# A change to a kernel

A Trainium2 kernel in raw Bass. Each change is traced through the code before it is run; then its result is given, and at the end why.

## The kernel

This version passes the check below. Parts that the changes do not touch are left out, as marked.

~~~python
from contextlib import ExitStack
import concourse.bass as bass
from concourse import mybir
F32 = mybir.dt.float32
BF16 = mybir.dt.bfloat16
ALU = mybir.AluOpType
ACT = mybir.ActivationFunctionType
P = 128
L = 512
NS = 16
TAPS = 4
DTR = 8
HR = 8
CR = 4
LAG = 3
GQ = 4
NG = 8
SLOPE = 0.01
SIGMOID_ZERO = -44.0
EPS = 1e-5
def mamba_sdf_kernel(nc, x, w_in_t, conv_w_t, conv_b, ln_w, ln_b, w_xproj_t, w_dt_t, b_dt, a_log,
                     d_skip, w_out_t, sw1_t, sb1, sw2_t, sb2, sw3, sb3, mw1_t, mw1_pt, mb1, mw2_bd, mb2,
                     mw3_bd, mb3, mw4_bd, mb4, center, group_mean, ones_mean, ident, pick, points, out):
    B, _, N = x.shape
    T = N // L
    PAIRS = T // 2
    with ExitStack() as ctx:
        def sb(name, shape, dt=F32):
            return ctx.enter_context(nc.sbuf_tensor(name, shape, dt))
        def sem(name):
            return ctx.enter_context(nc.semaphore(name))
# ... lines 32 to 68 left out
        X = sb("X", [P, N])
# ... lines 70 to 77 left out
        cs = sb("cs", [P, 1])
        s1r = sb("s1r", [P, 64])
        b1r = sb("b1r", [64, 1])
        arena = sb("arena", [P, 56 * L])
        def over(k, n):
            return arena[:, k * L:(k + n) * L]
        def halves(k):
            return over(k, 2).rearrange("p (h l) -> p h l", h=2)
        H = over(0, 2 * HR).rearrange("p (n h l) -> p n h l", n=HR, h=2)
        ch = [halves(16 + 2 * i) for i in range(CR)]
        csb = [over(24 + i, 1) for i in range(CR)]
        dbu = [halves(28 + 2 * i) for i in range(2)]
        dA = [halves(32 + 2 * i) for i in range(2)]
        delta = [halves(36 + 2 * i) for i in range(2)]
        du = [halves(40 + 2 * i) for i in range(2)]
        u = [halves(44 + 2 * i) for i in range(2)]
        sz = [halves(48 + 2 * i) for i in range(2)]
        yo = halves(52)
        exz = halves(54)
        carried = sb("carried", [P, NS, 2])
        bc = [sb(f"bc{i}", [96, L], BF16) for i in range(2)]
        ln = sb("ln", [P, L])
# ... lines 100 to 114 left out
        ps = ctx.enter_context(nc.psum_tensor("ps", [P, 8, L], F32))
# ... lines 116 to 135 left out
        s_dt, s_ab, s_rl, s_ed, s_sp, s_del, s_du = sem("s_dt"), sem("s_abs_dt"), sem("s_relu_dt"), sem("s_exp_dt"), sem("s_log_dt"), sem("s_delta"), sem("s_delta_u")
        s_B, s_C, s_mulb, s_dA0, s_dA1 = sem("s_B_spread"), sem("s_C_spread"), sem("s_dBu"), sem("s_decay0"), sem("s_decay1")
        s_dA = [s_dA0, s_dA1]
        s_scan = [sem("s_scan0"), sem("s_scan1")]
        s_Ccp, s_ch, s_sum = sem("s_C_copied"), sem("s_Ch"), sem("s_summed")
        s_yv, s_gate, s_o, s_res, s_st1 = sem("s_y_out"), sem("s_gated"), sem("s_projected"), sem("s_residual"), sem("s_stats1")
# ... lines 142 to 155 left out
        dve_counts = {s_xn: 1, s_car: 1, s_xnf: 1, s_kz: 1, s_last: NS // 4, s_kc: 1, s_rest: 1, s_mid: 2, s_lo: 1,
                      s_del: 1, s_du: 1, s_mulb: NS, s_scan[0]: NS, s_scan[1]: NS, s_yv: 1, s_res: 1, s_st1: 1,
                      s_f1l: 1, s_f2l: 1, s_l1: NG, s_l2: NG, s_lim: 1, s_ob: 1}
        def chunk_zero(eng, counts):
            for s, n in counts.items():
                eng.sem_inc(s, n)
# ... lines 162 to 169 left out
        W_ALL = 16 * len(loads)
        XPARTS = 8
        def fresh(eng, value):
            return eng.snap(eng.to_reg(value))
        def plain(eng):
            eng.sem_inc(s_carry, 1)
        def walk(eng, b, chunk):
            for par in range(2):
                chunk(fresh(eng, b * T + (1 + par)), fresh(eng, b * PAIRS + 1), par, par * L, par, par == 0, False)
            with eng.Fori(1, PAIRS - 1) as j:
                for par in range(2):
                    chunk(fresh(eng, b * T + j * 2 + (1 + par)), fresh(eng, b * PAIRS + j + 1), j * 2 + par,
                          fresh(eng, j * (2 * L) + par * L), par, False, False)
            for par in range(2):
                i = T - 2 + par
                chunk(fresh(eng, b * T + (i + 1)), fresh(eng, b * PAIRS + PAIRS), i, i * L, par, False, par == 1)
        block = ctx.enter_context(nc.Block())
        @block.sync
        def _(sp):
            chunk_zero(sp, {s_out[0]: 16, s_out[1]: 16})
            for dst, src in loads:
                sp.dma_start(dst, src).then_inc(s_w, 16)
            with sp.Fori(0, B) as b:
                sp.wait_ge(s_ob, b * T + 1)
                for k in range(XPARTS):
                    w = N // XPARTS
                    sp.dma_start(X[:, k * w:(k + 1) * w], x[b, :, k * w:(k + 1) * w]).then_inc(s_x, 16)
                def chunk(t, pair, i, col, par, first, last):
                    sp.wait_ge(s_ob, t + 1)
                    sp.dma_start(out[b, :, bass.ds(col, L)], ob[par]).then_inc(s_out[par], 16)
                walk(sp, b, chunk)
            for par in range(2):
                sp.wait_ge(s_out[par], 16 * (B * PAIRS + 1))
        @block.tensor
        def _(pe):
# ... lines 205 to 209 left out
            def group_norm(k, weights, width):
                pe.wait_ge(s_mv, k + 1)
                mm(pp[:, 0, 0:1], gmean[:, :], mv[:, 0:1], start=True, stop=True).then_inc(s_gm, 1)
                pe.wait_ge(s_vd, k + 1)
                mm(pp[:, 1, 0:1], gmean[:, :], vd[:, :], start=True, stop=True).then_inc(s_gv, 1)
                pe.wait_ge(s_gs, k + 1)
                mm(ps[0:width, 7, 0:1], weights, gs[:, :], start=True, stop=True).then_inc(s_cs, 1)
            def prep(t, col):
                def center_it():
                    pe.wait_ge(s_rl, t)
                    mm(pp[:, 0, :], cen_r[:, :], X[:, bass.ds(col, L)], start=True, stop=True).then_inc(s_cen, 1)
                def variance():
                    pe.wait_ge(s_sq, t + 1)
                    mm(pp[:, 1, :], omean[:, :].to_broadcast([P, P]), ln[:, :], start=True, stop=True).then_inc(s_var, 1)
                def z(h, start=False):
                    pe.wait_ge(s_xnf, t + 1)
                    if not start:
                        pe.wait_ge(s_res, t - 1)
                    pe.wait_ge(s_zc, t * 2 + h)
                    mm(qp, w_z[:, h * P:(h + 1) * P], xnf[:, TAPS - 1:], start=True, stop=True).then_inc(s_z, 1)
                def conv(h, a):
                    if h == 0 and a == 0:
                        pe.wait_ge(s_xnf, t + 1)
                        pe.wait_ge(s_lv, t + 1)
                    for k in range(a, a + 2):
                        m = mm(pp[:, h, :], w_conv[:, k, h, :], xnf[:, k:k + L], start=k == 0, stop=k == TAPS - 1)
                    if a == 2:
                        m.then_inc(s_cv, 1)
                def xdbl():
                    pe.wait_ge(s_u, t + 1)
                    for h in range(2):
                        m = mm(pp[0:104, 0, :], w_xp[:, h, :], u_of(t)[:, h, :], start=h == 0, stop=h == 1)
                    m.then_inc(s_xd, 1)
                def step_size():
                    pe.wait_ge(s_dts, t + 1)
                    pe.wait_ge(s_rest, t + 1)
                    for h in range(2):
                        m = mm(pp[:, h, :], w_dt[96:104, h, :], dts[96:104, :], start=True, stop=True)
                    m.then_inc(s_dt, 1)
                return center_it, variance, z, conv, xdbl, step_size
            par_now = [0]
            def u_of(t):
                return u[par_now[0]]
            def spread_b(t, n, par):
                if n == 0:
                    pe.wait_ge(s_lo, t + 1)
                pe.wait_ge(s_mulb, t * NS + (n - 1))
                mm(B_ps[n % 2], pk[:, n:n + 1].to_broadcast([96, P]), bc[par][:, :], start=True, stop=True).then_inc(s_B, 1)
            def spread_c(t, n, par):
                pe.wait_ge(s_Ccp, t * NS + n)
                mm(C_ps, pk[:, NS + n:NS + n + 1].to_broadcast([96, P]), bc[par][:, :], start=True, stop=True).then_inc(s_C, 1)
            def add_state(t, n):
                if n == 0:
                    pe.wait_ge(s_yv, t)
                pe.wait_ge(s_ch, t * NS + (n + 1))
                for h in range(2):
                    m = mm(y_ps[:, h, :], idn[:, :], ch[n % CR][:, h, :], start=n == 0, stop=n == NS - 1)
                m.then_inc(s_sum, 1)
            def project_out(t, z_ahead):
                pe.wait_ge(s_gate, t + 1)
                pe.wait_ge(s_zc, t * 2 + (4 if z_ahead else 2))
                for h in range(2):
                    m = mm(qp, w_out[:, h, :], yo[:, h, :], start=h == 0, stop=h == 1)
                m.then_inc(s_o, 1)
            def layer0(t, pair, i, col, par, first, last):
                par_now[0] = 1 - par
                if not last:
                    cen_, var_, z_, conv_, xd_, dt_ = prep(t + 1, col + L)
                for n in range(NS):
                    if n + 2 < NS:
                        spread_b(t, n + 2, par)
                    elif not last:
                        spread_b(t + 1, n + 2 - NS, 1 - par)
                    if n + 1 < NS:
                        spread_c(t, n + 1, par)
                    elif not last:
                        spread_c(t + 1, 0, 1 - par)
                    if not last:
                        if n == 0:
                            cen_()
                        if n == 1:
                            var_()
                    if n < LAG:
                        if not first:
                            add_state(t - 1, NS - LAG + n)
                    elif n == 4:
                        add_state(t, 0)
                    elif n == 5:
                        add_state(t, 1)
                        add_state(t, 2)
                    elif n > 5:
                        add_state(t, n - LAG)
                    if n == 6 and not first:
                        project_out(t - 1, True)
                    if not last:
                        if 3 <= n <= 6:
                            conv_((n - 3) // 2, 2 * ((n - 3) % 2))
                        if n in (8, 9):
                            z_(n - 8)
                        if n == 11:
                            xd_()
                        if n == 12:
                            dt_()
            def layer0_start(t):
                par_now[0] = 0
                cen_, var_, z_, conv_, xd_, dt_ = prep(t, 0)
                cen_()
                var_()
                for h in range(2):
                    for a in (0, 2):
                        conv_(h, a)
                z_(0, True)
                xd_()
                z_(1, True)
                dt_()
                spread_b(t, 0, 0)
                spread_b(t, 1, 0)
                spread_c(t, 0, 0)
            def layer0_end(t):
                for n in range(NS - LAG, NS):
                    add_state(t, n)
                project_out(t, False)
            def features(t, col, par):
                def first_layer():
                    pe.wait_ge(s_g, t)
                    mm(f_ps[0:64], s1r[:, :], X[:, bass.ds(col, L)], start=True, stop=True).then_inc(s_f1, 1)
                def second_layer():
                    pe.wait_ge(s_f1l, t + 1)
                    plain(pe)
                    mm(f_ps[0:32], s2[:, :], f1, start=True, stop=True).then_inc(s_f2, 1)
                def third_layer():
                    pe.wait_ge(s_f2l, t + 1)
                    mm(f_ps, gw[:, :], f2, start=True, stop=True).then_inc(s_gp, 1)
                return first_layer, second_layer, third_layer
            def mm2(t, k):
                pe.wait_ge(s_l1, t * NG + (k + 1))
                for half in range(2):
                    pe.wait_ge(s_t2, t * (2 * NG) + (2 * k + half - 1))
                    for j in range(2):
                        q = 2 * half + j
                        m = mm(m2_ps[half][:, j, :], m2[:, :], t1[k % 4][:, q, :], start=True, stop=True)
                    m.then_inc(s_m2, 1)
            def mm3(t, k):
                pe.wait_ge(s_l2, t * NG + (k + 1))
                pe.wait_ge(s_t3, t * NG + k)
                for s in range(2):
                    for e in range(2):
                        m = mm(m3_ps[64 * e:64 * e + 64, s, :], m3[:, :], t2[k % 4][:, 2 * s + e, :],
                               start=True, stop=True)
                m.then_inc(s_m3, 1)
            def mm4(t, k):
                pe.wait_ge(s_l3, t * NG + (k + 1))
                if k == 1:
                    pe.wait_ge(s_lim, t)
                for quadrant in range(4):
                    m = mm(m4_ps[32 * quadrant:32 * quadrant + 32, :], m4[:, k // 2, :],
                           t3[(k - 1 + quadrant // 2) % 4][:, quadrant % 2, :], start=k == 1, stop=k == NG - 1)
                m.then_inc(s_m4, 1)
            def layer1(t, pair, i, col, par, first, last):
                f_a, f_b, f_c = features(t + 1, col + L, 1 - par)
                for k in range(NG):
                    mm2(t, k)
                    if k >= 2:
                        mm3(t, k - 2)
                    elif not first:
                        mm3(t - 1, NG - 2 + k)
                    if k in (5, 7):
                        mm4(t, k - 4)
                    if k in (1, 3) and not first:
                        mm4(t - 1, NG - 4 + k)
                    if not last:
                        if k == 0:
                            f_a()
                        if k == 2:
                            f_b()
                        if k == 4:
                            f_c()
# ... lines 387 to 406 left out
        def _(act):
            A = nc.scalar.activation
# ... lines 409 to 412 left out
            def group_norm(k):
                act.wait_ge(s_gv, k + 1)
                A(lnv[:, :], pp[:, 1, 0:1], ACT.Ln, bias=epsc[:, :]).then_inc(s_lnv, 1)
                act.wait_ge(s_lnv, k + 1)
                A(gr[:, :], lnv[:, :], ACT.Exp, scale=-0.5).then_inc(s_gr, 1)
            def prep(t, start=False):
                def square():
                    act.wait_ge(s_cen, t + 1)
                    act.wait_ge(s_lo, t)
                    act.wait_ge(s_dt, t)
                    A(ln[:, :], pp[:, 0, :], ACT.Square, bias=cs[:, :]).then_inc(s_sq, 1)
                def rstd():
                    act.wait_ge(s_var, t + 1)
                    A(ln[:, :], pp[:, 1, :], ACT.Ln, bias=epsc[:, :]).then_inc(s_lv, 1)
                    act.wait_ge(s_lv, t + 1)
                    A(ln[:, :], ln[:, :], ACT.Exp, scale=-0.5).then_inc(s_rs, 1)
                def exp_of(v, limited, exp):
                    act.wait_ge(limited, t + 1)
                    A(v, v, ACT.Exp, scale=-1.0).then_inc(exp, 1)
                def log_of(v, exp, log):
                    act.wait_ge(exp, t + 1)
                    A(v, v, ACT.Ln, bias=1.0).then_inc(log, 1)
                def sigmoid_of(v, log, done):
                    act.wait_ge(log, t + 1)
                    A(v, v, ACT.Exp, scale=-1.0).then_inc(done, 1)
                def copy_z(par, h):
                    act.wait_ge(s_z, t * 2 + (h + 1))
                    if not start:
                        act.wait_ge(s_gate, t - 1)
                    A(sz[par][:, h, :], qp, ACT.Copy).then_inc(s_zc, 1)
                def copy_conv(par, h):
                    act.wait_ge(s_cv, t * 2 + (h + 1))
                    A(u[par][:, h, :], pp[:, h, :], ACT.Identity, bias=cb[:, h:h + 1]).then_inc(s_cc, 1)
                def sigmoid_z(step):
                    if step == 0:
                        exp_of(exz, s_kz, s_ez)
                    if step == 1:
                        log_of(exz, s_ez, s_lz)
                    if step == 2:
                        sigmoid_of(exz, s_lz, s_rz)
                def sigmoid_c(step):
                    if step == 0:
                        exp_of(ex[:, :, :], s_kc, s_ec)
                    if step == 1:
                        log_of(ex[:, :, :], s_ec, s_lc)
                    if step == 2:
                        sigmoid_of(ex[:, :, :], s_lc, s_rc)
                def parts(par):
                    act.wait_ge(s_xd, t + 1)
                    A(bc[par][:, :], pp[0:96, 0, :], ACT.Copy).then_inc(s_hi, 1)
                    act.wait_ge(s_dt, t)
                    A(dts[96:104, :], pp[96:104, 0, :], ACT.Copy).then_inc(s_dts, 1)
# ... lines 465 to 476 left out
                def softplus():
                    act.wait_ge(s_ab, t + 1)
                    A(ex[:, :, :], ex[:, :, :], ACT.Exp, scale=-1.0).then_inc(s_ed, 1)
                    act.wait_ge(s_ed, t + 1)
                    A(ex[:, :, :], ex[:, :, :], ACT.Ln, bias=1.0).then_inc(s_sp, 1)
                return square, rstd, copy_conv, sigmoid_c, copy_z, sigmoid_z, parts, linear_parts, softplus
            def decay(t, n, par):
                if n == 0:
                    act.wait_ge(s_del, t + 1)
                for h in range(2):
                    act.wait_ge(s_scan[h], t * NS + (n - 1))
                    A(dA[n % 2][:, h, :], delta[par][:, h, :], ACT.Exp, scale=a_neg[:, h, n:n + 1]).then_inc(s_dA[h], 1)
            def copy_c(t, n):
                act.wait_ge(s_C, t * NS + (n + 1))
                act.wait_ge(s_ch, t * NS + (n + 1 - CR))
                A(csb[n % CR], C_ps, ACT.Copy).then_inc(s_Ccp, 1)
            def layer0(t, pair, i, col, par, first, last):
                sq_, rs_, cc_, ec_, zc_, ez_, parts_, lp_, sp_ = prep(t + 1)
                for n in range(NS):
                    if n + 1 < NS:
                        decay(t, n + 1, par)
                        copy_c(t, n + 1)
                    elif not last:
                        decay(t + 1, 0, 1 - par)
                        copy_c(t + 1, 0)
                    if not last:
                        if n == 0:
                            sq_()
                        if n == 1:
                            rs_()
                        if n in (5, 6):
                            cc_(1 - par, n - 5)
                        if n in (7, 8, 9):
                            ec_(n - 7)
                        if n in (8, 9):
                            zc_(1 - par, n - 8)
                        if n in (10, 11, 14):
                            ez_({10: 0, 11: 1, 14: 2}[n])
                        if n == 11:
                            parts_(1 - par)
                        if n == 12:
                            lp_(1 - par)
                        if n == 13:
                            sp_()
            def features(t, par):
                def first_layer():
                    act.wait_ge(s_f1, t + 1)
                    act.wait_ge(s_f2, t)
                    A(f1, f_ps[0:64], ACT.Identity, bias=b1r[:, :]).then_inc(s_f1a, 1)
                def second_layer():
                    act.wait_ge(s_f2, t + 1)
                    act.wait_ge(s_gp, t)
                    A(f2, f_ps[0:32], ACT.Identity, bias=bs2[:, :]).then_inc(s_f2a, 1)
                def third_layer():
                    act.wait_ge(s_gp, t + 1)
                    A(g[par], f_ps, ACT.Copy).then_inc(s_g, 1)
                return first_layer, second_layer, third_layer
            def bias1(t, k, par):
                if k == 0:
                    act.wait_ge(s_g, t + 1)
                act.wait_ge(s_m2, t * (2 * NG) + 2 * (k - 3))
                for q in range(GQ - 2):
                    m = A(t1[k % 4][:, q, :], g[par], ACT.Identity, bias=ptb[:, GQ * k + q:GQ * k + q + 1])
                m.then_inc(s_t1, 1)
            def bias2(t, k, half):
                act.wait_ge(s_m2, t * (2 * NG) + (2 * k + half + 1))
                if half == 0:
                    act.wait_ge(s_m3, t * NG + (k - 3))
                A(t2[k % 4][:, 2 * half:2 * half + 2, :], m2_ps[half], ACT.Identity, bias=bm2[:, :]).then_inc(s_t2, 1)
            def bias3(t, k):
                act.wait_ge(s_m3, t * NG + (k + 1))
                act.wait_ge(s_m4, t * (NG // 2) + (k // 2 - 1))
                act.wait_ge(s_l3, t * NG + (k - 1))
                A(t3[k % 4], m3_ps, ACT.Relu, bias=bm3s[:, 1:2], scale=1 - SLOPE)
                A(t3s[k % 2], m3_ps, ACT.Identity, bias=bm3s[:, 0:1], scale=SLOPE).then_inc(s_t3, 1)
            def sdf(t):
                act.wait_ge(s_lim, t + 1)
                A(sg, sg, ACT.Exp, scale=-1.0).then_inc(s_e, 1)
                act.wait_ge(s_e, t + 1)
                A(sg, sg, ACT.Ln, bias=1.0).then_inc(s_le, 1)
                act.wait_ge(s_le, t + 1)
                A(sg, sg, ACT.Exp, scale=-1.0).then_inc(s_sg, 1)
            def layer1(t, pair, i, col, par, first, last):
                f_a, f_b, f_c = features(t + 1, 1 - par)
                for k in range(NG):
                    bias2(t, k, 0)
                    nxt = (t, k + 2, par) if k + 2 < NG else (t + 1, k + 2 - NG, 1 - par)
                    ahead = k + 2 < NG or not last
                    if ahead:
                        bias1(*nxt)
                    bias2(t, k, 1)
                    if k >= 2:
                        bias3(t, k - 2)
                    elif not first:
                        bias3(t - 1, NG - 2 + k)
                    if k == 5 and not first:
                        sdf(t - 1)
                    if not last:
                        if k == 0:
                            f_a()
                        if k == 2:
                            f_b()
                        if k == 4:
                            f_c()
            act.wait_ge(s_dve0, 1)
            with act.Fori(0, B) as b:
# ... lines 583 to 598 left out
                    ez_(step)
                decay(t0, 0, 0)
                copy_c(t0, 0)
                walk(act, b, layer0)
                group_norm(b * 2 + 1)
                act.wait_ge(s_nb, b * 2 + 2)
                t1st = fresh(act, b * T + 1)
# ... lines 606 to 615 left out
        def _(pool):
            chunk_zero(pool, pool_counts)
            def gate(t, par):
                pool.wait_ge(s_yv, t + 1)
                pool.wait_ge(s_sz, t + 1)
                nc.gpsimd.tensor_tensor(yo, yo, sz[par], ALU.mult).then_inc(s_gate, 1)
            def times_c(t, n):
                pool.wait_ge(s_Ccp, t * NS + (n + 1))
                pool.wait_ge(s_scan[0], t * NS + (n + 1))
                pool.wait_ge(s_scan[1], t * NS + (n + 1))
                pool.wait_ge(s_sum, t * NS + (n + 1 - CR))
                c = csb[n % CR].rearrange("p (o l) -> p o l", o=1).to_broadcast([P, 2, L])
                nc.gpsimd.tensor_tensor(ch[n % CR], H[:, n % HR, :, :], c, ALU.mult).then_inc(s_ch, 1)
            def silu_c(t, par):
                pool.wait_ge(s_rc, t + 1)
                nc.gpsimd.tensor_tensor(u[par], u[par], ex[:, :, :], ALU.mult).then_inc(s_u, 1)
            def silu_z(t, par):
                pool.wait_ge(s_rz, t + 1)
                nc.gpsimd.tensor_tensor(sz[par], sz[par], exz, ALU.mult).then_inc(s_sz, 1)
            def layer0(t, pair, i, col, par, first, last):
                for n in range(NS):
                    if n == 9 and not last:
                        silu_c(t + 1, 1 - par)
                    times_c(t, n)
                    if n == 14 and not last:
                        silu_z(t + 1, 1 - par)
                    if n == 3 and not first:
                        gate(t - 1, 1 - par)
            def bias1_last(t, k, par):
                if k == 0:
                    pool.wait_ge(s_g, t + 1)
                pool.wait_ge(s_m2, t * (2 * NG) + 2 * (k - 3))
                q = GQ * k + GQ - 2
                features = g[par].rearrange("p (o l) -> p o l", o=1).to_broadcast([P, 2, L])
                quads = ptb[:, q:q + 2].rearrange("p (q o) -> p q o", o=1).to_broadcast([P, 2, L])
                nc.gpsimd.tensor_tensor(t1[k % 4][:, GQ - 2:, :], features, quads, ALU.add).then_inc(s_t1p, 1)
            def leaky3(t, k):
                pool.wait_ge(s_t3, t * NG + (k + 1))
                nc.gpsimd.tensor_tensor(t3[k % 4], t3[k % 4], t3s[k % 2], ALU.add).then_inc(s_l3, 1)
            def layer1(t, pair, i, col, par, first, last):
                for k in range(NG):
                    if k + 2 < NG:
                        bias1_last(t, k + 2, par)
                    elif not last:
                        bias1_last(t + 1, k + 2 - NG, 1 - par)
                    if k >= 2:
                        leaky3(t, k - 2)
                    elif not first:
                        leaky3(t - 1, NG - 2 + k)
# ... lines 665 to 678 left out
        def _(dve):
            V = nc.vector
# ... lines 681 to 695 left out
            def group_norm(k):
                plain(dve)
                V.bn_aggr(mv[:, :], stats[:, :, :]).then_inc(s_mv, 1)
                dve.wait_ge(s_gm, k + 1)
                dve.wait_ge(s_mv, k + 1)
                V.tensor_tensor(dev[:, :], mv[:, 0:1], pp[:, 0, 0:1], ALU.subtract).then_inc(s_dev, 1)
                dve.wait_ge(s_dev, k + 1)
                V.scalar_tensor_tensor(out=vd[:, :], in0=dev[:, :], scalar=dev[:, :], in1=mv[:, 1:2],
                                       op0=ALU.mult, op1=ALU.add).then_inc(s_vd, 1)
                dve.wait_ge(s_gr, k + 1)
                V.scalar_tensor_tensor(out=gs[:, :], in0=pp[:, 0, 0:1], scalar=-1.0, in1=gr[:, :],
                                       op0=ALU.mult, op1=ALU.mult).then_inc(s_gs, 1)
                dve.wait_ge(s_cs, k + 1)
            def prep(t):
                def normed():
                    dve.wait_ge(s_rs, t + 1)
                    V.scalar_tensor_tensor(out=ln[:, :], in0=pp[:, 0, :], scalar=cs[:, :], in1=ln[:, :],
                                           op0=ALU.add, op1=ALU.mult).then_inc(s_xn, 1)
                def affine(carry):
                    dve.wait_ge(s_cv, t * 2)
                    dve.wait_ge(s_z, t * 2)
                    if carry:
                        V.tensor_copy(xnf[:, 0:TAPS - 1], xnf[:, L:L + TAPS - 1]).then_inc(s_car, 1)
                    else:
                        V.memset(xnf[:, 0:TAPS - 1], 0.0).then_inc(s_car, 1)
                    dve.wait_ge(s_car, t + 1)
                    dve.wait_ge(s_xn, t + 1)
                    V.tensor_scalar(xnf[:, TAPS - 1:], ln[:, :], lnw[:, :], lnb[:, :], ALU.mult, ALU.add).then_inc(s_xnf, 1)
                def limit_c(par):
                    dve.wait_ge(s_cc, t * 2 + 2)
                    V.tensor_scalar(ex[:, :, :], u[par], SIGMOID_ZERO, None, ALU.max).then_inc(s_kc, 1)
                def limit_z(par):
                    dve.wait_ge(s_zc, t * 2 + 2)
                    dve.wait_ge(s_sz, t)
                    V.tensor_scalar(exz, sz[par], SIGMOID_ZERO, None, ALU.max).then_inc(s_kz, 1)
                def parts(par):
                    dve.wait_ge(s_hi, t + 1)
                    dve.wait_ge(s_xnf, t + 1)
                    dve.wait_ge(s_u, t + 1)
                    V.tensor_tensor(ln[0:96, :], pp[0:96, 0, :], bc[par][:, :], ALU.subtract).then_inc(s_rest, 1)
                    dve.wait_ge(s_rest, t + 1)
                    V.tensor_copy(bc[par][32:64, :], ln[32:64, :]).then_inc(s_mid, 1)
                    V.tensor_copy(mid, ln[64:96, :]).then_inc(s_mid, 1)
                    dve.wait_ge(s_mid, t * 2 + 2)
                    V.tensor_tensor(bc[par][64:96, :], ln[64:96, :], mid, ALU.subtract).then_inc(s_lo, 1)
                def steps(par):
                    dve.wait_ge(s_sp, t + 1)
                    dve.wait_ge(s_rl, t + 1)
                    V.tensor_tensor(delta[par], delta[par], ex[:, :, :], ALU.add).then_inc(s_del, 1)
                    dve.wait_ge(s_del, t + 1)
                    V.tensor_tensor(du[par], delta[par], u[par], ALU.mult).then_inc(s_du, 1)
                return normed, affine, limit_c, limit_z, parts, steps
            def times_b(t, n, par):
                dve.wait_ge(s_B, t * NS + (n + 1))
                dve.wait_ge(s_scan[1], t * NS + (n - 1))
                if n == 0:
                    dve.wait_ge(s_du, t + 1)
                bb = B_ps[n % 2].rearrange("p (o l) -> p o l", o=1).to_broadcast([P, 2, L])
                V.tensor_tensor(dbu[n % 2], du[par], bb, ALU.mult).then_inc(s_mulb, 1)
            def keep_last(t, n, first):
                if n == 0 and first:
                    dve.sem_inc(s_last, 1)
                    return
                dve.wait_ge(s_scan[0], t * NS + n)
                dve.wait_ge(s_scan[1], t * NS + n)
                m, k = (n - 4) % NS, (n - 4) % HR
                V.tensor_copy(carried[:, m:m + 4, :], H[:, k:k + 4, :, L - 1]).then_inc(s_last, 1)
            def scan(t, n):
                dve.wait_ge(s_mulb, t * NS + (n + 1))
                dve.wait_ge(s_ch, t * NS + (n + 1 - HR))
                dve.wait_ge(s_last, t * (NS // 4) + n // 4)
                for h in range(2):
                    dve.wait_ge(s_dA[h], t * NS + (n + 1))
                    V.tensor_tensor_scan(H[:, n % HR, h, :], dA[n % 2][:, h, :], dbu[n % 2][:, h, :],
                                         carried[:, n, h:h + 1], ALU.mult, ALU.add).then_inc(s_scan[h], 1)
            def y_out(t, par):
                dve.wait_ge(s_sum, t * NS + NS)
                dve.wait_ge(s_o, t)
                for h in range(2):
                    m = V.scalar_tensor_tensor(out=yo[:, h, :], in0=u[par][:, h, :], scalar=dsk[:, h:h + 1],
                                               in1=y_ps[:, h, :], op0=ALU.mult, op1=ALU.add)
                m.then_inc(s_yv, 1)
            def residual(t, col, i):
                xc = X[:, bass.ds(col, L)]
                st = stats[:, bass.ds(i, 1), :].rearrange("p o s -> p (o s)")
                dve.wait_ge(s_o, t + 1)
                V.tensor_tensor(xc, xc, qp, ALU.add).then_inc(s_res, 1)
                dve.wait_ge(s_res, t + 1)
                plain(dve)
                V.bn_stats(st, xc).then_inc(s_st1, 1)
            def layer0(t, pair, i, col, par, first, last):
                n_, a_, lc_, lz_, pa_, st_ = prep(t + 1)
                for n in range(NS):
                    if n + 1 < NS:
                        times_b(t, n + 1, par)
                    elif not last:
                        times_b(t + 1, 0, 1 - par)
                    if n % 4 == 0:
                        keep_last(t, n, first)
                    scan(t, n)
                    if n == 3 and not first:
                        y_out(t - 1, 1 - par)
                    if n == 7 and not first:
                        residual(t - 1, col - L, i - 1)
                    if not last:
                        if n == 2:
                            n_()
                            a_(True)
                        if n == 6:
                            lc_(1 - par)
                        if n == 9:
                            lz_(1 - par)
                        if n == 11:
                            pa_(1 - par)
                        if n == 14:
                            st_(1 - par)
            def leaky(ap, s):
                V.scalar_tensor_tensor(out=ap, in0=ap, scalar=SLOPE, in1=ap, op0=ALU.mult, op1=ALU.max).then_inc(s, 1)
            def features(t):
                def first_layer():
                    dve.wait_ge(s_f1a, t + 1)
                    leaky(f1, s_f1l)
                def second_layer():
                    dve.wait_ge(s_f2a, t + 1)
                    leaky(f2, s_f2l)
                return first_layer, second_layer
            def flat(ap):
                return ap.rearrange("p k l -> p (k l)")
            def leaky1(t, k):
                dve.wait_ge(s_t1, t * NG + (k + 1))
                dve.wait_ge(s_t1p, t * NG + (k + 1))
                leaky(flat(t1[k % 4]), s_l1)
            def leaky2(t, k):
                dve.wait_ge(s_t2, t * (2 * NG) + (2 * k + 2))
                leaky(flat(t2[k % 4]), s_l2)
            def limit(t):
                dve.wait_ge(s_m4, t * (NG // 2) + NG // 2)
                dve.wait_ge(s_ob, t)
                V.tensor_scalar(sg, m4_ps, bm4[:, :], SIGMOID_ZERO, ALU.add, ALU.max).then_inc(s_lim, 1)
            def sdf(t, col, par):
                dve.wait_ge(s_sg, t + 1)
                V.tensor_tensor(ob[par], sg, X[:, bass.ds(col, L)], ALU.add).then_inc(s_ob, 1)
            def layer1(t, pair, i, col, par, first, last):
                f_a, f_b = features(t + 1)
                for k in range(NG):
                    if k + 1 < NG:
                        leaky1(t, k + 1)
                    elif not last:
                        leaky1(t + 1, 0)
                    leaky2(t, k)
                    if k == 4 and not first:
                        limit(t - 1)
                    if k == 6 and not first:
                        if par == 1:
                            dve.wait_ge(s_out[0], pair * 16)
                        else:
                            dve.wait_ge(s_out[1], (pair - 1) * 16)
                        sdf(t - 1, col - L, 1 - par)
                    if not last:
                        if k == 1:
                            f_a()
                        if k == 3:
                            f_b()
            with dve.Fori(0, B) as b:
                t0 = fresh(dve, b * T + 1)
                dve.wait_ge(s_x, (b + 1) * (16 * XPARTS))
                for par in range(2):
                    dve.wait_ge(s_out[par], b * (16 * PAIRS) + 16)
                plain(dve)
                with dve.Fori(0, T) as i:
                    V.bn_stats(stats[:, bass.ds(i, 1), :].rearrange("p o s -> p (o s)"), X[:, bass.ds(i * L, L)]).then_inc(s_st, 1)
                dve.wait_ge(s_st, (b + 1) * T)
                group_norm(b * 2)
                V.tensor_scalar(cen_r[:, :], cen[:, :], gr[:, :], None, ALU.mult).then_inc(s_agg, 1)
                V.tensor_copy(cs[:, :], ps[:, 7, 0:1]).then_inc(s_h0, 1)
                V.memset(carried[:, :, :], 0.0).then_inc(s_h0, 1)
# ... lines 872 to 902 left out
def kernel(**inputs):
# ... lines 904 to 911 left out
    def halves(a):
        return np.ascontiguousarray(a.reshape(2, P, -1).transpose(1, 0, 2))
    def col(a):
        return np.ascontiguousarray(a.reshape(-1, 1))
# ... lines 916 to 940 left out
    arrays = dict(
# ... lines 942 to 954 left out
        mw1_t=np.tile(mw1[:, :16].T, (1, 4)), mw1_pt=col(np.tile(mw1[:, 16], 4)), mb1=col(np.tile(q["L1_conv_mb1"], 4)),
        mw2_bd=mw2_bd, mb2=col(np.tile(q["L1_conv_mb2"], 4)), mw3_bd=mw3_bd, mb3=col(np.tile(q["L1_conv_mb3"], 8)),
        mw4_bd=mw4_bd, mb4=col(np.tile(q["L1_conv_mb4"], P)),
# ... lines 958 to 961 left out
    for name, a in arrays.items():
        a = np.ascontiguousarray(a)
        feed["in_" + name] = a
        args.append(nc.dram_tensor("in_" + name, a.shape, mb.dt.from_np(a.dtype), kind="ExternalInput").ap())
    out = nc.dram_tensor("out", (B, C, Hh * Ww), mb.dt.float32, kind="ExternalOutput").ap()
# ... lines 967 to 970 left out
~~~

## The check

Each version is built for the chip and then run in the instruction-level simulator with its race detector on. The run must end, and the outputs must be finite and agree with the reference within bounds. A version can fail by a data race, a semaphore race, a deadlock, NaN or inf, wrong values, a read of memory that it has not written, or a refusal by the build. The simulator fills memory that was never written with NaN and refuses most reads of bytes that still belong to an earlier tile.

## Change 1, to the kernel above

~~~diff
--- before.py
+++ after.py
@@ -12,7 +12,8 @@
 DTR = 8
 HR = 8
 CR = 4
-LAG = 3
+SUMS_BEFORE = {0: (14,), 1: (15,)}
+SUMS = {4: (0,), 5: (1,), 6: (2,), 7: (3,), 8: (4,), 9: (5, 6), 10: (7,), 11: (8,), 12: (9,), 13: (10, 11), 14: (12,), 15: (13,)}
 GQ = 4
 NG = 8
 SLOPE = 0.01
@@ -78,7 +79,7 @@
         cs = sb("cs", [P, 1])
         s1r = sb("s1r", [P, 64])
         b1r = sb("b1r", [64, 1])
-        arena = sb("arena", [P, 56 * L])
+        arena = sb("arena", [P, 58 * L])
         def over(k, n):
             return arena[:, k * L:(k + n) * L]
         def halves(k):
@@ -86,14 +87,14 @@
         H = over(0, 2 * HR).rearrange("p (n h l) -> p n h l", n=HR, h=2)
         ch = [halves(16 + 2 * i) for i in range(CR)]
         csb = [over(24 + i, 1) for i in range(CR)]
-        dbu = [halves(28 + 2 * i) for i in range(2)]
-        dA = [halves(32 + 2 * i) for i in range(2)]
-        delta = [halves(36 + 2 * i) for i in range(2)]
-        du = [halves(40 + 2 * i) for i in range(2)]
-        u = [halves(44 + 2 * i) for i in range(2)]
-        sz = [halves(48 + 2 * i) for i in range(2)]
-        yo = halves(52)
-        exz = halves(54)
+        dbu = [halves(28 + 2 * i) for i in range(4)]
+        dA = [halves(36 + 2 * i) for i in range(2)]
+        delta = [halves(40 + 2 * i) for i in range(2)]
+        du = halves(44)
+        u = [halves(46 + 2 * i) for i in range(2)]
+        sz = [halves(50 + 2 * i) for i in range(2)]
+        yo = halves(54)
+        exz = halves(56)
         carried = sb("carried", [P, NS, 2])
         bc = [sb(f"bc{i}", [96, L], BF16) for i in range(2)]
         ln = sb("ln", [P, L])
@@ -175,14 +176,14 @@
             eng.sem_inc(s_carry, 1)
         def walk(eng, b, chunk):
             for par in range(2):
-                chunk(fresh(eng, b * T + (1 + par)), fresh(eng, b * PAIRS + 1), par, par * L, par, par == 0, False)
+                chunk(fresh(eng, b * T + (1 + par)), fresh(eng, b * PAIRS + 1), par, par * L, par, par == 0, 2)
             with eng.Fori(1, PAIRS - 1) as j:
                 for par in range(2):
                     chunk(fresh(eng, b * T + j * 2 + (1 + par)), fresh(eng, b * PAIRS + j + 1), j * 2 + par,
-                          fresh(eng, j * (2 * L) + par * L), par, False, False)
+                          fresh(eng, j * (2 * L) + par * L), par, False, 2)
             for par in range(2):
                 i = T - 2 + par
-                chunk(fresh(eng, b * T + (i + 1)), fresh(eng, b * PAIRS + PAIRS), i, i * L, par, False, par == 1)
+                chunk(fresh(eng, b * T + (i + 1)), fresh(eng, b * PAIRS + PAIRS), i, i * L, par, False, 1 - par)
         block = ctx.enter_context(nc.Block())
         @block.sync
         def _(sp):
@@ -194,7 +195,7 @@
                 for k in range(XPARTS):
                     w = N // XPARTS
                     sp.dma_start(X[:, k * w:(k + 1) * w], x[b, :, k * w:(k + 1) * w]).then_inc(s_x, 16)
-                def chunk(t, pair, i, col, par, first, last):
+                def chunk(t, pair, i, col, par, first, ahead):
                     sp.wait_ge(s_ob, t + 1)
                     sp.dma_start(out[b, :, bass.ds(col, L)], ob[par]).then_inc(s_out[par], 16)
                 walk(sp, b, chunk)
@@ -271,45 +272,41 @@
                 for h in range(2):
                     m = mm(qp, w_out[:, h, :], yo[:, h, :], start=h == 0, stop=h == 1)
                 m.then_inc(s_o, 1)
-            def layer0(t, pair, i, col, par, first, last):
+            def layer0(t, pair, i, col, par, first, ahead):
                 par_now[0] = 1 - par
-                if not last:
+                if ahead:
                     cen_, var_, z_, conv_, xd_, dt_ = prep(t + 1, col + L)
+                if ahead == 2:
+                    next_cen = prep(t + 2, col + 2 * L)[0]
                 for n in range(NS):
                     if n + 2 < NS:
                         spread_b(t, n + 2, par)
-                    elif not last:
+                    elif ahead:
                         spread_b(t + 1, n + 2 - NS, 1 - par)
                     if n + 1 < NS:
                         spread_c(t, n + 1, par)
-                    elif not last:
+                    elif ahead:
                         spread_c(t + 1, 0, 1 - par)
-                    if not last:
-                        if n == 0:
-                            cen_()
-                        if n == 1:
-                            var_()
-                    if n < LAG:
-                        if not first:
-                            add_state(t - 1, NS - LAG + n)
-                    elif n == 4:
-                        add_state(t, 0)
-                    elif n == 5:
-                        add_state(t, 1)
-                        add_state(t, 2)
-                    elif n > 5:
-                        add_state(t, n - LAG)
+                    if n == 0 and ahead:
+                        var_()
+                    if not first:
+                        for k in SUMS_BEFORE.get(n, ()):
+                            add_state(t - 1, k)
+                    for k in SUMS.get(n, ()):
+                        add_state(t, k)
                     if n == 6 and not first:
                         project_out(t - 1, True)
-                    if not last:
-                        if 3 <= n <= 6:
-                            conv_((n - 3) // 2, 2 * ((n - 3) % 2))
-                        if n in (8, 9):
-                            z_(n - 8)
-                        if n == 11:
+                    if ahead:
+                        if 2 <= n <= 5:
+                            conv_((n - 2) // 2, 2 * (n % 2))
+                        if n in (7, 9):
+                            z_((n - 7) // 2)
+                        if n == 10:
                             xd_()
                         if n == 12:
                             dt_()
+                    if n == NS - 1 and ahead == 2:
+                        next_cen()
             def layer0_start(t):
                 par_now[0] = 0
                 cen_, var_, z_, conv_, xd_, dt_ = prep(t, 0)
@@ -325,8 +322,9 @@
                 spread_b(t, 0, 0)
                 spread_b(t, 1, 0)
                 spread_c(t, 0, 0)
+                prep(t + 1, L)[0]()
             def layer0_end(t):
-                for n in range(NS - LAG, NS):
+                for n in (14, 15):
                     add_state(t, n)
                 project_out(t, False)
             def features(t, col, par):
@@ -365,7 +363,7 @@
                     m = mm(m4_ps[32 * quadrant:32 * quadrant + 32, :], m4[:, k // 2, :],
                            t3[(k - 1 + quadrant // 2) % 4][:, quadrant % 2, :], start=k == 1, stop=k == NG - 1)
                 m.then_inc(s_m4, 1)
-            def layer1(t, pair, i, col, par, first, last):
+            def layer1(t, pair, i, col, par, first, ahead):
                 f_a, f_b, f_c = features(t + 1, col + L, 1 - par)
                 for k in range(NG):
                     mm2(t, k)
@@ -377,7 +375,7 @@
                         mm4(t, k - 4)
                     if k in (1, 3) and not first:
                         mm4(t - 1, NG - 4 + k)
-                    if not last:
+                    if ahead:
                         if k == 0:
                             f_a()
                         if k == 2:
@@ -442,6 +440,8 @@
                     A(sz[par][:, h, :], qp, ACT.Copy).then_inc(s_zc, 1)
                 def copy_conv(par, h):
                     act.wait_ge(s_cv, t * 2 + (h + 1))
+                    if not start and h == 0:
+                        act.wait_ge(s_yv, t - 1)
                     A(u[par][:, h, :], pp[:, h, :], ACT.Identity, bias=cb[:, h:h + 1]).then_inc(s_cc, 1)
                 def sigmoid_z(step):
                     if step == 0:
@@ -490,34 +490,37 @@
                 act.wait_ge(s_C, t * NS + (n + 1))
                 act.wait_ge(s_ch, t * NS + (n + 1 - CR))
                 A(csb[n % CR], C_ps, ACT.Copy).then_inc(s_Ccp, 1)
-            def layer0(t, pair, i, col, par, first, last):
+            def layer0(t, pair, i, col, par, first, ahead):
                 sq_, rs_, cc_, ec_, zc_, ez_, parts_, lp_, sp_ = prep(t + 1)
+                next_sq = prep(t + 2)[0]
                 for n in range(NS):
                     if n + 1 < NS:
                         decay(t, n + 1, par)
                         copy_c(t, n + 1)
-                    elif not last:
+                    elif ahead:
                         decay(t + 1, 0, 1 - par)
                         copy_c(t + 1, 0)
-                    if not last:
+                    if ahead:
                         if n == 0:
-                            sq_()
-                        if n == 1:
                             rs_()
-                        if n in (5, 6):
-                            cc_(1 - par, n - 5)
-                        if n in (7, 8, 9):
+                        if n in (4, 6):
+                            cc_(1 - par, (n - 4) // 2)
+                        if n in (7, 8):
                             ec_(n - 7)
+                        if n == 8:
+                            ec_(2)
                         if n in (8, 9):
                             zc_(1 - par, n - 8)
-                        if n in (10, 11, 14):
-                            ez_({10: 0, 11: 1, 14: 2}[n])
-                        if n == 11:
+                        if n in (11, 12, 14):
+                            ez_({11: 0, 12: 1, 14: 2}[n])
+                        if n == 10:
                             parts_(1 - par)
                         if n == 12:
                             lp_(1 - par)
                         if n == 13:
                             sp_()
+                    if n == NS - 1 and ahead == 2:
+                        next_sq()
             def features(t, par):
                 def first_layer():
                     act.wait_ge(s_f1, t + 1)
@@ -556,12 +559,12 @@
                 A(sg, sg, ACT.Ln, bias=1.0).then_inc(s_le, 1)
                 act.wait_ge(s_le, t + 1)
                 A(sg, sg, ACT.Exp, scale=-1.0).then_inc(s_sg, 1)
-            def layer1(t, pair, i, col, par, first, last):
+            def layer1(t, pair, i, col, par, first, ahead):
                 f_a, f_b, f_c = features(t + 1, 1 - par)
                 for k in range(NG):
                     bias2(t, k, 0)
                     nxt = (t, k + 2, par) if k + 2 < NG else (t + 1, k + 2 - NG, 1 - par)
-                    ahead = k + 2 < NG or not last
+                    ahead = k + 2 < NG or ahead > 0
                     if ahead:
                         bias1(*nxt)
                     bias2(t, k, 1)
@@ -571,7 +574,7 @@
                         bias3(t - 1, NG - 2 + k)
                     if k == 5 and not first:
                         sdf(t - 1)
-                    if not last:
+                    if ahead:
                         if k == 0:
                             f_a()
                         if k == 2:
@@ -599,6 +602,7 @@
                     ez_(step)
                 decay(t0, 0, 0)
                 copy_c(t0, 0)
+                prep(t0 + 1)[0]()
                 walk(act, b, layer0)
                 group_norm(b * 2 + 1)
                 act.wait_ge(s_nb, b * 2 + 2)
@@ -632,12 +636,12 @@
             def silu_z(t, par):
                 pool.wait_ge(s_rz, t + 1)
                 nc.gpsimd.tensor_tensor(sz[par], sz[par], exz, ALU.mult).then_inc(s_sz, 1)
-            def layer0(t, pair, i, col, par, first, last):
+            def layer0(t, pair, i, col, par, first, ahead):
                 for n in range(NS):
-                    if n == 9 and not last:
+                    if n == 9 and ahead:
                         silu_c(t + 1, 1 - par)
                     times_c(t, n)
-                    if n == 14 and not last:
+                    if n == 14 and ahead:
                         silu_z(t + 1, 1 - par)
                     if n == 3 and not first:
                         gate(t - 1, 1 - par)
@@ -652,11 +656,11 @@
             def leaky3(t, k):
                 pool.wait_ge(s_t3, t * NG + (k + 1))
                 nc.gpsimd.tensor_tensor(t3[k % 4], t3[k % 4], t3s[k % 2], ALU.add).then_inc(s_l3, 1)
-            def layer1(t, pair, i, col, par, first, last):
+            def layer1(t, pair, i, col, par, first, ahead):
                 for k in range(NG):
                     if k + 2 < NG:
                         bias1_last(t, k + 2, par)
-                    elif not last:
+                    elif ahead:
                         bias1_last(t + 1, k + 2 - NG, 1 - par)
                     if k >= 2:
                         leaky3(t, k - 2)
@@ -743,15 +747,16 @@
                     dve.wait_ge(s_rl, t + 1)
                     V.tensor_tensor(delta[par], delta[par], ex[:, :, :], ALU.add).then_inc(s_del, 1)
                     dve.wait_ge(s_del, t + 1)
-                    V.tensor_tensor(du[par], delta[par], u[par], ALU.mult).then_inc(s_du, 1)
+                    dve.wait_ge(s_mulb, t * NS)
+                    V.tensor_tensor(du, delta[par], u[par], ALU.mult).then_inc(s_du, 1)
                 return normed, affine, limit_c, limit_z, parts, steps
             def times_b(t, n, par):
                 dve.wait_ge(s_B, t * NS + (n + 1))
-                dve.wait_ge(s_scan[1], t * NS + (n - 1))
+                dve.wait_ge(s_scan[1], t * NS + (n - 3))
                 if n == 0:
                     dve.wait_ge(s_du, t + 1)
                 bb = B_ps[n % 2].rearrange("p (o l) -> p o l", o=1).to_broadcast([P, 2, L])
-                V.tensor_tensor(dbu[n % 2], du[par], bb, ALU.mult).then_inc(s_mulb, 1)
+                V.tensor_tensor(dbu[n % 4], du, bb, ALU.mult).then_inc(s_mulb, 1)
             def keep_last(t, n, first):
                 if n == 0 and first:
                     dve.sem_inc(s_last, 1)
@@ -766,7 +771,7 @@
                 dve.wait_ge(s_last, t * (NS // 4) + n // 4)
                 for h in range(2):
                     dve.wait_ge(s_dA[h], t * NS + (n + 1))
-                    V.tensor_tensor_scan(H[:, n % HR, h, :], dA[n % 2][:, h, :], dbu[n % 2][:, h, :],
+                    V.tensor_tensor_scan(H[:, n % HR, h, :], dA[n % 2][:, h, :], dbu[n % 4][:, h, :],
                                          carried[:, n, h:h + 1], ALU.mult, ALU.add).then_inc(s_scan[h], 1)
             def y_out(t, par):
                 dve.wait_ge(s_sum, t * NS + NS)
@@ -783,27 +788,27 @@
                 dve.wait_ge(s_res, t + 1)
                 plain(dve)
                 V.bn_stats(st, xc).then_inc(s_st1, 1)
-            def layer0(t, pair, i, col, par, first, last):
+            def layer0(t, pair, i, col, par, first, ahead):
                 n_, a_, lc_, lz_, pa_, st_ = prep(t + 1)
                 for n in range(NS):
                     if n + 1 < NS:
                         times_b(t, n + 1, par)
-                    elif not last:
+                    elif ahead:
                         times_b(t + 1, 0, 1 - par)
                     if n % 4 == 0:
                         keep_last(t, n, first)
                     scan(t, n)
-                    if n == 3 and not first:
+                    if n == 2 and not first:
                         y_out(t - 1, 1 - par)
                     if n == 7 and not first:
                         residual(t - 1, col - L, i - 1)
-                    if not last:
-                        if n == 2:
+                    if ahead:
+                        if n == 1:
                             n_()
                             a_(True)
-                        if n == 6:
+                        if n == 7:
                             lc_(1 - par)
-                        if n == 9:
+                        if n == 10:
                             lz_(1 - par)
                         if n == 11:
                             pa_(1 - par)
@@ -835,12 +840,12 @@
             def sdf(t, col, par):
                 dve.wait_ge(s_sg, t + 1)
                 V.tensor_tensor(ob[par], sg, X[:, bass.ds(col, L)], ALU.add).then_inc(s_ob, 1)
-            def layer1(t, pair, i, col, par, first, last):
+            def layer1(t, pair, i, col, par, first, ahead):
                 f_a, f_b = features(t + 1)
                 for k in range(NG):
                     if k + 1 < NG:
                         leaky1(t, k + 1)
-                    elif not last:
+                    elif ahead:
                         leaky1(t + 1, 0)
                     leaky2(t, k)
                     if k == 4 and not first:
@@ -851,7 +856,7 @@
                         else:
                             dve.wait_ge(s_out[1], (pair - 1) * 16)
                         sdf(t - 1, col - L, 1 - par)
-                    if not last:
+                    if ahead:
                         if k == 1:
                             f_a()
                         if k == 3:
~~~

### Trace

1. The hunks, in order.
 - `LAG` goes; `SUMS_BEFORE` and `SUMS` say when the y sums are issued.
 - `arena` grows from 56 to 58 blocks; `dbu` has four slots, `du` one, and later regions move up.
 - `walk` passes `ahead` (2, 1, 0) in place of `last`; SP renames its parameter.
 - PE `layer0`: centring runs one chunk earlier, and sums, conv, z and xdbl move. `layer0_start` centres chunk t+1; `layer0_end` sums 14 and 15. PE `layer1` is renamed.
 - ACT: `copy_conv` gains a wait on `s_yv`; `layer0` is retimed with `next_sq`; `layer1` now says `ahead = k + 2 < NG or ahead > 0`; the start squares t0+1.
 - Pool: renames.
 - DVE: `du` waits on `s_mulb`; `times_b` looks back 3; `layer0` is retimed; `layer1` is renamed.

2. Sum tables. `SUMS` lists 0 to 13 once each at n = 4..15, and 14 and 15 follow at n = 0 and 1 of the next chunk or in `layer0_end`. That gives 16 per chunk, in order. Is every state ready in time? `times_c(t,4)` needs `s_sum` at t*16+1, given by PE at n=4; `times_c(8)` needs sum 4, issued at n=8; `times_c(15)` needs sum 11, issued at n=13. The two tables feed the ring of CR = 4 slots without a cycle. Sum 0 still waits for `s_yv, t` before restarting `y_ps`, and DVE's `y_out(t-1)` at n=2 supplies it.

3. Arena layout. H takes 0..15, ch 16..23, csb 24..27, dbu 28..35, dA 36..39, delta 40..43, du 44..45, u 46..49, sz 50..53, yo 54..55, exz 56..57. There is no overlap, and the last block fits 58. Growth is 2*512*4 = 4096 bytes per partition. N and lines 70 to 135 are left out (kernel), so the total cannot be formed.

4. `dbu` in four slots. `times_b(t,n)` overwrites the slot of n-4. The wait `s_scan[1]` at t*16+n-3 means scans 0..n-4 of the chunk are complete on half 1, and half 0 precedes it on DVE's strict FIFO. For n=0, t*16-3 reaches scan 12 of the previous chunk, whose slot is 12%4 = 0. The scan reads `dbu[n % 4]`, the same slot. Closed by `n - 3`.

5. One `du`. Does `steps` for t+1 overwrite it while chunk t still multiplies? Inside `prep(t+1)` the wait is `s_mulb` at (t+1)*16, the completion of `times_b(t,15)`. That one is issued at the top of iteration 14, before `st_` in the same iteration, so the wait is met and does not lock DVE. `times_b(t+1,0)` at n=15 waits for `s_du`.

6. Early centring. At n=15 of chunk t, PE writes `pp[:, 0, :]` for t+2 after `s_rl` reaches t+2, the mark for chunk t+1. ACT's `lp_` at n=12 leads to that mark; its lines are left out (linear_parts). `square` rewrites `ln` after `s_lo` t+2 and `s_dt` t+2. `var_` at n=0 waits for `s_sq`. DVE `n_()` at n=1 waits for `s_rs`, and the conv at n=2 waits for `s_xnf`, so bank 0 is not overwritten before `normed` reads it. Columns: `ahead == 2` last holds at i = T-3, so `col + 2 * L` ends on column block T-1, in bounds. At the start, `prep(t + 1, L)[0]()` follows `dt_` on PE, and ACT's matching square follows its own start work.

7. Conv, z and xdbl. n=2,3 give h=0 with a=0,2; n=4,5 give h=1. ACT copies at n=4 and 6; `copy_conv` waits `s_yv` ≥ t, the completion of `y_out(t-1)`, which reads the `u` slot being replaced. `y_out` needs sum 15 from PE n=1. `lc_` at DVE n=7 needs the n=6 copy. `z_(0)` at PE n=7 needs `s_res`, whose `residual` follows `scan(7)` and `project_out` at PE n=6. ACT takes the exps at n=7,8, Pool's `silu_c` precedes `times_c(9)`, PE `xd_` runs at n=10, ACT `parts_` at n=10 and DVE `pa_` at n=11. Each supplier precedes its waiter in the other queues; no ring of waits appears in `layer0`.

8. ACT `layer1`. Is the name safe? Before, `ahead` was a local beside the parameter `last`. Now the parameter itself is called `ahead`, and `ahead = k + 2 < NG or ahead > 0` rebinds it inside the loop. For chunks with 2 or 1 it becomes True and nothing changes. For the last chunk `walk` passes `1 - par` = 0. At k=0, `0 + 2 < 8` is True, so `ahead` is True; the later `if ahead: if k == 0: f_a()` then runs. At k=6 and 7 the expression is `False or True > 0`, again True, so the flag never returns to false. ACT therefore emits `f_a`, `f_b`, `f_c` and two `bias1` for a chunk past the end.

9. Who supplies them? In `f_a`, `features(t + 1, ...)` waits `s_f1` ≥ t+2 at the last t = b*T+T. PE's `layer1` does not rebind `ahead`; with 0 it skips its own `f_a()`, so the last `s_f1` increment of the walk is for t itself and leaves the count at t+1, one short. ACT's queue is in order, so everything behind the wait stops.

10. Could PE supply it later, from the next batch? ACT stops at k=0 of the last chunk after `bias2(t,0,·)`, `bias1(t,2)` and `bias3(t-1,6)`. PE at k=3 runs `mm2(t,3)`, waiting `s_l1` at t*8+4. DVE's `leaky1(t,3)` needs `s_t1` from `bias1(t,3)`, which ACT issues only at k=1. So PE stops inside the walk and cannot reach another batch. DVE, Pool and SP's output waits then stop too. The ring is closed: ACT waits for PE, PE for DVE, DVE for ACT.

11. Remaining places. Pool and DVE `layer1` only test `ahead`, with no rebinding. New operands keep the engines and memories of the old ones; `du` and `dbu` are SBUF fp32.

12. Weighing. The `layer0` retiming holds in the printed lines, with the hidden space total and `linear_parts` the remaining doubt. The rebinding in ACT's `layer1` is certain on every schedule and strikes in the last chunk of the first batch, before any wrong value can be compared. The forecast is a deadlock, with ACT waiting on `s_f1`.

Verdict before the run: it deadlocks (chance of passing: 3 in 100).

### Result

The version deadlocked.

~~~text
DeadlockException: Deadlock detected!
simulate(): machine quiescent with 15 timeline(s) still parked — deadlock:
  Core 0: ACT waits for PE, PE waits for ACT.
  The program has branches, so an instruction said to be still to come may never run.
  Core 0: ACT is stuck at I-5407 (RegisterAlu, just before kernel.py:528): s_f1 (Sem171) is 33 and must be >= 34. PE I-1610 (Matmult, kernel.py:333) adds 1 on each pass of its loop, and PE is stuck in that loop at I-2704; 5 more instructions would add to it.
  Core 0: PE is stuck at I-2704 (Matmult, kernel.py:348): s_h2_biased (Sem183) is 514 and must be >= 515. ACT I-4326 (Activation, kernel.py:548) adds 1 on each pass of its loop, and ACT is stuck in that loop at I-5407; 95 more instructions would add to it.
  Core 0: DVE is stuck at I-9530 (TensorScalarPtr, kernel.py:818): s_h2_biased (Sem183) is 514 and must be >= 516. ACT I-4326 (Activation, kernel.py:548) adds 1 on each pass of its loop, and ACT is stuck in that loop at I-5407; 95 more instructions would add to it.
  Core 0: SP is stuck at I-9646 (FusedRegOps, just before kernel.py:200): s_out_ready (Sem193) is 31 and must 
~~~

## Trying a fix

Steps 8 and 9 found this: ACT's rebound `ahead` stays True in the last chunk, so `f_a` at line 528 waits for `s_f1` 34 while PE, skipping its own, leaves 33. A repair must keep the parameter intact; testing the `bias1` condition directly does that.

~~~diff
--- before.py
+++ after.py
@@ -565,6 +565,5 @@
                     bias2(t, k, 0)
                     nxt = (t, k + 2, par) if k + 2 < NG else (t + 1, k + 2 - NG, 1 - par)
-                    ahead = k + 2 < NG or ahead > 0
-                    if ahead:
+                    if k + 2 < NG or ahead:
                         bias1(*nxt)
                     bias2(t, k, 1)
~~~

With the parameter left at 0 in the last chunk, ACT issues `bias1` only for k below 6 and skips all three feature layers, as PE, DVE and Pool do. No count or space total changes. The first batch's `layer0` already ended before this stop; what remains is a hidden mistake in the retimed counts of a later batch, or a value error in `layer0` that only the final comparison can show. A pass is likely. Chance of passing: 90 in 100.

The patched version passed the check.

The pass confirms that ACT's last chunk no longer stops the walk and that any later batches (`B` is not printed) and the final comparison hold in the simulator; the patched version was not run on a chip. The words "as PE, DVE and Pool do" above are too wide: PE and DVE skip their feature layers, while Pool has none and skips `bias1_last` for k = 6 and 7. The patch cures the fault. It adds no wait, gives up no part of the change and keeps every retimed line. The printed `layer1` of PE, Pool and DVE only test `ahead`, so no other printed place needs mending.

## Why change 1 failed

The deciding rule is Python's, applied to the code: a parameter assigned inside the loop keeps the new value for every later test, so ACT's guard no longer agreed with PE's. Before the change the local `ahead` sat beside a separate `last`, which guarded the feature calls. A chip would hang as well (not run), since PE cannot reach another increment of `s_f1` while ACT waits for it.

The trace in hindsight. Step 8 decided it, with step 9 giving the count that is one short; both hold.

Step 10 is false in where the others stop. "PE at k=3 runs `mm2(t,3)`, waiting `s_l1` at t*8+4": PE stops earlier, at `mm2(t,2)` half 0, on `s_t2` (s_h2_biased in the message) at 515 against 514. "ACT waits for PE, PE for DVE, DVE for ACT": PE waits for ACT directly, and DVE stops at `leaky2(t,1)` on 516, also for ACT.

Steps 3 and 6 leaned on left-out lines (N, buffer sizes, `linear_parts`). That the build reached simulation settles the space doubt, and the pass of the patched version bears out the `layer0` retiming under this check. Step 3's "lines 70 to 135 are left out" is too wide: lines 78 to 99 and line 115 are printed.

To carry over. When a parameter is renamed or replaced in a builder function, look for a local of the new name assigned anywhere in its body, and check that each guard on one engine still agrees with its partner's guard for every value passed, the last chunk's included.
